# A change to a kernel

A Trainium2 kernel in raw Bass. Each change is traced through the code before it is run; then its result is given, and at the end why.

## The inputs

The reference program's inputs, by name, type and shape:

~~~text
x: float32 [2, 1024, 256]
ctx_1024: float32 [2, 77, 256]
fside_1x16xSxS2_0: float32 [1, 16, 1024, 77]
mask_Bx1x1xS2_ff0: float32 [2, 1, 1, 77]
L0_attn_Wq: float32 [256, 256]
L0_attn_Wk: float32 [256, 256]
L0_attn_Wv: float32 [256, 256]
L0_attn_Wff: float32 [256, 256]
L0_attn_bff: float32 [256]
L0_xattn_Wq: float32 [256, 1024]
L0_xattn_Wk: float32 [256, 1024]
L0_xattn_Wv: float32 [256, 1024]
L0_xattn_Wo: float32 [1024, 256]
L0_xattn_bo: float32 [256]
L0_ffn_ln_g: float32 [256]
L0_ffn_ln_b: float32 [256]
L0_ffn_attn_w: float32 [256, 256]
L0_ffn_attn_b: float32 [256]
L0_ffn_gate_w: float32 [256, 8]
L0_ffn_w1: float32 [8, 256, 1024]
L0_ffn_b1: float32 [8, 1024]
L0_ffn_w2: float32 [8, 1024, 256]
L0_ffn_b2: float32 [8, 256]
L0_ffn_next_w: float32 [256, 256]
L0_ffn_next_b: float32 [256]
L1_attn_adj_rows: int32 [32768]
L1_attn_adj_cols: int32 [32768]
L1_attn_adj_vals: float32 [32768]
L1_attn_wq: float32 [256, 64]
L1_attn_wk: float32 [256, 64]
L1_attn_wv_w: float32 [256, 256]
L1_attn_wv_b: float32 [256]
L1_attn_qkv_w: float32 [256, 1536]
L1_attn_out_w: float32 [512, 256]
L1_attn_out_b: float32 [256]
L1_attn_conv_w: float32 [8, 1, 33, 1]
L1_xattn_Wq: float32 [256, 1024]
L1_xattn_Wk: float32 [256, 1024]
L1_xattn_Wv: float32 [256, 1024]
L1_xattn_Wo: float32 [1024, 256]
L1_ffn_Wg: float32 [8, 256, 256]
L1_ffn_Wu: float32 [8, 256, 256]
L1_ffn_Wd: float32 [8, 256, 256]
L1_ffn_Wr: float32 [256, 8]
L1_ffn_temperature: float32 [1]
~~~

## The kernel

This version passes the check below. Parts that the changes do not touch are left out, as marked.

~~~python
from contextlib import ExitStack
import numpy as np
import concourse.bass as bass
from concourse import mybir
F32 = mybir.dt.float32
F32R = mybir.dt.float32r
BF16 = mybir.dt.bfloat16
I32 = mybir.dt.int32
ALU = mybir.AluOpType
ACT = mybir.ActivationFunctionType
AX = mybir.AxisListType.X
class Signal:
    def __init__(self, sem, raised=0):
        self.sem, self.raised, self.base, self.step = sem, raised, raised, 1
    def up(self):
        self.raised += self.step
        return self.sem, self.step
    def take(self, step):
        self.base, self.step = self.raised, step
        return self
    @property
    def count(self):
        return (self.raised - self.base) // self.step
class Engine:
    def __init__(self, e, order):
        self.e, self.order, self.passed = e, order, {}
    def wait_ge(self, signal, n):
        self.wait_value(signal, signal.base + n * signal.step)
    def wait_value(self, signal, value):
        if value > self.passed.get(signal.sem.name, 0):
            self.passed[signal.sem.name] = value
            self.e.wait_ge(signal.sem, value)
    def step(self, ins, signal=None):
        signal = signal or self.order
        ins.then_inc(*signal.up())
        self.wait_ge(signal, signal.count)
    def mark(self, ins):
        ins.then_inc(*self.order.up())
        return self.order.count
class Kernel:
    def __init__(self, nc, ctx, A):
        self.nc, self.ctx, self.A = nc, ctx, A
        self.idle = [Signal(ctx.enter_context(nc.semaphore(f"s{i}"))) for i in range(150)]
        self.taken = []
        orders = [self.lasting() for _ in range(5)]
        self.pe, self.dve, self.act, self.pool, self.sp = [
            Engine(e, o) for e, o in zip((nc.tensor, nc.vector, nc.scalar, nc.gpsimd, nc.sync), orders)]
        self.orders = orders
        self.ends = []
    def lasting(self, step=1):
        return self.idle.pop(0).take(step)
    def semaphore_for(self, step=1):
        s = self.idle.pop(0).take(step)
        self.taken.append(s)
        return s
    def signals(self, n, step=1):
        return [self.semaphore_for(step) for _ in range(n)]
    def landing(self):
        return self.semaphore_for(16)
    def close(self):
        self.ends = [(s, s.raised) for s in self.taken + self.orders]
        self.idle += self.taken
        self.taken = []
    def behind(self, engine):
        for s, value in self.ends:
            engine.wait_value(s, value)
    def run(self, block, tensor, vector, scalar, gpsimd, sync):
        block.tensor(tensor)
        block.vector(vector)
        block.scalar(scalar)
        block.gpsimd(gpsimd)
        block.sync(sync)
        self.close()
    def sb(self, c, name, shape, dt=F32):
        return c.enter_context(self.nc.sbuf_tensor(name, shape, dt))
def mm(pe, o, l, r, first=True, last=True):
    return pe.e.matmul(o, l, r, start=first, stop=last, skip_group_check=True)
def tt(v, o, a, b, op):
    return v.e.tensor_tensor(o, a, b, op)
def ts(v, o, a, s1, s2, op0, op1):
    if op1 is None:
        return v.e.tensor_scalar(o, a, s1, None, op0)
    return v.e.tensor_scalar(o, a, s1, s2, op0, op1)
def sst(v, o, a, s, b, op0, op1):
    return v.e.scalar_tensor_tensor(out=o, in0=a, scalar=s, in1=b, op0=op0, op1=op1)
def red(v, o, i, op):
    return v.e.tensor_reduce(o, i, AX, op)
def raw(ap):
    return ap.bitcast(F32) if ap.dtype == F32R else ap
def dma(q, o, i):
    return q.e.dma_start(raw(o), raw(i))
def numbered(jobs):
    n, out = {}, {}
    for job in jobs:
        n[job[0]] = out[job] = n.get(job[0], 0) + 1
    return out
class Edges:
    NB = 4
    LOTS = 64
    def __init__(self, K, c):
        self.K = K
        nc, sb = K.nc, K.sb
        self.adj = nc.dram_tensor("adj", [1024 * 1024 + 128, 1], F32, kind="Internal").ap()
        self.kdram = nc.dram_tensor("adj_key", [256, 128], F32, kind="Internal").ap()
# ... lines 105 to 149 left out
    def parts_dve(self, v, bank):
# ... lines 151 to 161 left out
        v.step(tt(v, self.GP[:, :], self.GP[:, :], self.PL[:, 2:4], ALU.mult))
        v.e.tensor_copy(self.VP[:, :, 3:5], self.GP[:, :].unsqueeze(1).broadcast_to([128, 256, 2])).then_inc(*self.vp_dve.up())
        v.step(ts(v, self.TH[:, 0:1], self.GP[:, 0:1], 1.5, 2.0 ** -66, ALU.mult, ALU.max))
        ins = ts(v, self.PL[:, 2:3], self.PL[:, 2:3], 2.0 ** 100, None, ALU.mult, None)
        v.step(ins)
        v.step(sst(v, self.TH[:, 1:2], self.GP[:, 1:2], 1.5, self.PL[:, 2:3], ALU.mult, ALU.add))
    def setup_pe(self, pe, ident, bank):
        pe.wait_ge(self.key_dve, 1)
        for i in range(2):
            pe.e.transpose(bank[:, 128 * i:128 * i + 128], self.EL[:, i, :], ident)
        for i in range(2):
            ins = pe.e.transpose(bank[:, 256 + 128 * i:384 + 128 * i], self.EV[:, i, :], ident)
        ins.then_inc(*self.turn_pe.up())
    def places_pool(self, g):
        g.step(g.e.iota(self.PL[:, 0:1], [[0, 1]], base=0, channel_multiplier=1,
                        allow_small_or_imprecise_dtypes=True))
        g.step(g.e.iota(self.own[:, :], [[0, 1]], base=1024 * 1024, channel_multiplier=1,
                        allow_small_or_imprecise_dtypes=True), self.consts)
    def powers_dve(self, v):
        log4 = 1.3862943611198906
        v.wait_ge(self.consts, 1)
        ts(v, self.GP[:, 0:1], self.PL[:, 0:1], -log4, 31 * log4, ALU.mult, ALU.add)
        ins = ts(v, self.GP[:, 1:2], self.PL[:, 0:1], -log4, 95 * log4, ALU.mult, ALU.add)
        v.step(ins)
        ts(v, self.GP[:, :], self.GP[:, :], 31 * log4, None, ALU.min, None).then_inc(*self.place_dve.up())
    def powers_act(self, s):
        s.wait_ge(self.place_dve, 1)
        s.e.activation(self.GP[:, :], self.GP[:, :], ACT.Exp).then_inc(*self.power_act.up())
    def edges_sp(self, sp):
        A = self.K.A
        for d, n in ((self.ER, "L1_attn_adj_rows"), (self.EC, "L1_attn_adj_cols"), (self.EV, "L1_attn_adj_vals")):
            dma(sp, d[:, :, :], A[n].rearrange("(a p e) -> p a e", p=128, e=128)).then_inc(*self.edges_in.up())
    def setup_sp(self, sp):
        sp.wait_ge(self.key_dve, 1)
        dma(sp, self.kdram.rearrange("(a p) e -> p a e", p=128), self.EL[:, :, :]).then_inc(*self.key_out.up())
        self.load_sp(sp, 0)
        self.load_sp(sp, 1)
    def load_sp(self, sp, i):
        src = self.kdram[self.NB * i:self.NB * i + self.NB, :].rearrange("a e -> (a e)").rearrange("(o n) -> o n", o=1)
        sp.wait_ge(self.key_out, 1)
        if i > 1:
            sp.wait_ge(self.equal_dve, i - 1)
        dma(sp, self.KR[:, i % 2, :, :].rearrange("p a e -> p (a e)"),
            src.broadcast_to([128, self.NB * 128])).then_inc(*self.keys_in[i % 2].up())
    def step_sp(self, sp, i):
        if i + 2 < self.LOTS:
            self.load_sp(sp, i + 2)
    def equal(self, v, i):
        NB = self.NB
        v.wait_ge(self.keys_in[i % 2], i // 2 + 1)
        v.wait_ge(self.kc_dve, 1)
        if i > 1:
            v.wait_ge(self.sum_pe, i - 1)
        tt(v, self.EQ[:, i % 2, :, :], self.KR[:, i % 2, :, :],
           self.KC[:, NB * i:NB * i + NB].unsqueeze(2).broadcast_to([128, NB, 128]), ALU.is_equal).then_inc(*self.equal_dve.up())
    def step_dve(self, v, i, bank):
        if i < self.LOTS:
# ... lines 219 to 235 left out
    def step_pe(self, pe, i, bank):
        k, NB = i - 1, self.NB
        pe.wait_ge(self.equal_dve, k + 1)
        pe.wait_ge(self.vp_dve, 1)
        for j in range(NB):
            ins = mm(pe, bank[:, 5 * j:5 * j + 5], self.EQ[:, k % 2, j, :], self.VP[:, NB * k + j, :])
        ins.then_inc(*self.sum_pe.up())
    def zero_sp(self, sp, i):
        sp.wait_ge(self.zero_pool, 1)
        dma(sp, self.adj[0:1024 * 1024, :].rearrange("(a p k n) o -> a p k (n o)", p=128, k=8, n=256)[i],
            self.zt[:, :].unsqueeze(1).broadcast_to([128, 8, 256])).then_inc(*self.zero_out.up())
        if i == 3:
            dma(sp, self.adj[1024 * 1024:1024 * 1024 + 128, :], self.zt[:, 0:1]).then_inc(*self.zero_out.up())
    def send(self, g, n=1, lots=4):
        for _ in range(n):
            k = self.sent
            if k < 256 and k // 64 < lots:
                self.sent += 1
                g.wait_ge(self.ready_dve, k // 64 + 1)
                g.wait_ge(self.zero_out, 5)
                if k:
                    g.wait_ge(self.added[(k - 1) % 2], (k - 1) // 2 + 1)
                g.e.indirect_dma_start(self.adj, bass.IndirectOffsetOnAxis(ap=self.IXE[:, k:k + 1], axis=0),
                                       self.EE[:, k:k + 1], None,
                                       compute_op=ALU.add).then_inc(*self.added[k % 2].up())
def transposed(K, pe, src, k, bk, done):
    pe.e.transpose(K.bank(bk)[:, 0:128], src[:, k, 0:128], K.ident[:, :])
    pe.e.transpose(K.bank(bk)[:, 128:256], src[:, k, 128:256], K.ident[:, :]).then_inc(*done.up())
def halves(ap):
    return ap.rearrange("p (c n) -> p c n", c=2)
def norm_dve(K, v, k, src, dst, var_dve, sd_act, done):
    st = K.stt[:, k % 4, :]
    v.step(v.e.bn_stats(st[:, 0:6], src))
    v.e.bn_aggr(st[:, 6:8], st[:, 0:6]).then_inc(*var_dve.up())
    v.wait_ge(sd_act, var_dve.count)
    v.step(v.e.reciprocal(st[:, 8:9], st[:, 9:10]))
    v.e.tensor_scalar(dst, src, st[:, 6:7], st[:, 8:9], ALU.subtract, ALU.mult).then_inc(*done.up())
def norm_act(K, s, k, n, var_dve, sd_act):
    st = K.stt[:, k % 4, :]
    s.wait_ge(var_dve, n)
    s.e.activation(st[:, 9:10], st[:, 7:8], ACT.Sqrt, bias=K.epsc[:, 0:1]).then_inc(*sd_act.up())
def stats_dve(K, v, var_dve, sd_act, before):
    SA = K.SA
    for i in range(16):
        before(i)
        ins = v.e.bn_stats(SA[:, i, 0:6], K.X[:, i, :])
    v.step(ins)
    for i in range(16):
        ins = v.e.bn_aggr(SA[:, i, 6:8], SA[:, i, 0:6])
    ins.then_inc(*var_dve.up())
    v.wait_ge(sd_act, var_dve.count)
    v.step(v.e.reciprocal(SA[:, :, 8], SA[:, :, 9]))
def stats_act(K, s, n, var_dve, sd_act):
    s.wait_ge(var_dve, n)
    s.e.activation(K.SA[:, :, 9], K.SA[:, :, 7], ACT.Sqrt, bias=K.epsc[:, 0:1]).then_inc(*sd_act.up())
def standard(K, v, i, dst):
    return v.e.tensor_scalar(dst, K.X[:, i, :], K.SA[:, i, 6:7], K.SA[:, i, 8:9], ALU.subtract, ALU.mult)
def stage_a(K, block):
    A, X, XT, ident, bank = K.A, K.X, K.XT, K.ident, K.bank
    pe, v, s, g, sp = K.pe, K.dve, K.act, K.pool, K.sp
    c = ExitStack()
    sb = K.sb
    NP = 7
    PB = [sb(c, f"a_P{i}", [128, 2, 512]) for i in range(NP)]
    OU = [sb(c, f"a_OU{i}", [128, 512]) for i in range(2)]
    RB = [sb(c, f"a_RB{i}", [128, 512]) for i in range(2)]
    SQ = sb(c, "a_SQ", [128, 16])
    RQ = sb(c, "a_RQ", [128, 16])
    QS = [sb(c, f"a_QS{i}", [128, 2, 1024], F32R) for i in range(3)]
    KS = [sb(c, f"a_KS{i}", [128, 2, 1024], F32R) for i in range(3)]
    HL = [sb(c, f"a_{n}", [128, 1024], F32R) for n in ("QH", "QL", "KH", "KL")]
    VA = sb(c, "a_VA", [128, 8, 16, 32])
    OT = sb(c, "a_OT", [128, 4, 1024])
    WL = [sb(c, f"a_{n}", [128, 2, 256]) for n in ("WQL", "WKL")]
    WP = [sb(c, f"a_{n}", [128, 2, 256]) for n in ("WQ", "WK")]
    WV = sb(c, "a_WV", [128, 2, 256])
    WF = sb(c, "a_WF", [128, 4, 256])
    sel = sb(c, "a_sel", [128, 128])
    MX = sb(c, "a_MX", [128, 2, 2, 2, 4, 2])
    MM = sb(c, "a_MM", [128, 16])
    MT = sb(c, "a_MT", [16, 2, 128], F32R)
    mdram = K.nc.dram_tensor("a_m", [2, 16, 128], F32R, kind="Internal").ap()
    sdram = K.nc.dram_tensor("a_s", [4, 512], F32, kind="Internal").ap()
    rdram = K.nc.dram_tensor("a_r", [128, 16], F32, kind="Internal").ap()
    x_in = [K.landing() for _ in range(4)]
    wq_in, wk_in, wv_in, wf_in, bf_in = [K.landing() for _ in range(5)]
    stack_in = [K.landing() for _ in range(3)]
    m_out = [K.landing() for _ in range(2)]
    m_in = [K.landing() for _ in range(2)]
    s_out, s_in, r_out, r_in = [K.landing() for _ in range(4)]
    ident_pool, eps_pool, sel_pool, ones_pool, va_pool, wf_pool, ot_pool, wp_dve = K.signals(8)
    fill = K.signals(3)
    xt_pe, xt_act, prep_pe, prep_act, prep_dve, prepv_pe, prepv_act = K.signals(7)
    smax_pe, smax_dve, mrow_dve, mrow_pe, mt_dve, st_pe, st_act, pv_pe = K.signals(8)
    ou_act, sel_pe, rb_dve, rq_dve, out_pe, out_dve, var_dve, sd_act, norm_done, xn_pe, xn_act = K.signals(11)
    E = K.edges
    U = [(b, g4, qh) for b in range(2) for g4 in range(4) for qh in range(2)]
    def schedule():
        for i in range(8):
            yield "xt", i
        for half in range(2):
            for which in range(2):
                yield "prep", 0, 0, half, which
        yield "stack", 0
        yield "stack", 1
        for kt in range(8):
            yield "prep_v", 0, kt
        yield "edges",
        for i in range(8, 16):
            yield "xt", i
        yield "parts",
        late = {}
        for u, b, gi in ((0, 0, 1), (3, 1, 0), (7, 1, 1)):
            for q in range(4):
# ... lines 350 to 359 left out
            late.setdefault(divmod(8 * 16 + 17 + 2 * i, 16), []).append(("turn", i))
        step = 0
        for j in range(16):
            yield "s", 0, j
        yield "row", 0
        yield "m", 0
        for j in range(10):
            yield "s", 1, j
        yield "wf",
        for u in range(16):
            for n in range(16):
                yield "st", u, n, 0
                if n < 6 and u + 1 < 16:
                    yield "s", u + 1, n + 10
                if n >= 6 and u + 2 < 16:
                    yield "s", u + 2, n - 6
                if n == 5 and u + 1 < 16:
                    yield "row", u + 1
                yield "st", u, n, 1
                if n == 8 and u + 1 < 16:
                    yield "m", u + 1
                if n == 1 and u:
                    yield "pv", u - 1, 3
                    yield "turn_ou", u - 1
                if n in (5, 9, 13):
                    yield "pv", u, n // 4 - 1
                yield from late.get((u, n), ())
                if u:
                    if n == 3:
                        yield "spread", u - 1
                    if n == 6:
                        yield "recip", u - 1
                    if n == 14:
                        yield "scale", u - 1
                if n % 4 == 3 and step <= 64:
                    yield "edge", step
                    step += 1
                if n % 2 == 1:
                    yield "send", u, n
        yield "pv", 15, 3
        yield "turn_ou", 15
        yield "scale", 15
        while step <= 64:
            yield "edge", step
            step += 1
        for i in range(9):
            if i < 8:
                yield "out", 1, i
            if i:
                yield "turn", 7 + i
    jobs = list(schedule())
    nth = numbered(jobs)
    place, couples, singles = {}, 0, 0
    for job in jobs:
        if job[0] in ("s", "prep", "edges", "m", "out") or job[0] == "edge" and job[1] or job == ("scale", 15):
            place[job] = 2 * (couples % 2)
            couples += 1
        elif job[0] in ("st", "xt", "prep_v", "turn"):
# ... lines 418 to 425 left out
    def stacked(b, gi):
        k = 4 * b + 2 * gi
        return [(stack_in[i % 3], 12 * (i // 3 + 1)) for i in (k - 2, k - 1) if i >= 0]
    def tensor(_):
        free = {}
        def bank_free(bk):
            if bk in free:
                pe.wait_ge(*free[bk])
        for job in jobs:
# ... lines 435 to 443 left out
            elif kind == "prep":
                b, gi, half, which = a
                W = WP[which]
# ... lines 447 to 449 left out
                pe.wait_ge(xt_act, 8 * b + 4 * half + 4)
                mm(pe, bank(bk), W[:, 0, gi * 128:gi * 128 + 128], XT[:, 0, src], True, False)
                mm(pe, bank(bk), W[:, 1, gi * 128:gi * 128 + 128], XT[:, 1, src], False, True).then_inc(*prep_pe.up())
                free[bk] = (prep_dve, nth[job])
            elif kind == "prep_v":
# ... lines 455 to 458 left out
                pe.wait_ge(xt_act, 8 * (b + 1))
                mm(pe, bank(bk)[:, 0:256], XT[:, 0, src], WV[:, 0, :], True, False)
                mm(pe, bank(bk)[:, 0:256], XT[:, 1, src], WV[:, 1, :], False, True).then_inc(*prepv_pe.up())
                free[bk] = (prepv_act, nth[job])
            elif kind == "edges":
# ... lines 464 to 470 left out
            elif kind == "s":
                u, j = a
                b, g4, qh = U[u]
                kh, j = divmod(j, 8)
                cc, qt = divmod(j, 4)
                k = 4 * b + g4
                pe.wait_ge(stack_in[k % 3], 12 * (k // 3 + 1))
                bank_free(bk)
                for e in range(2):
                    rows = slice(64 * e, 64 * e + 48)
                    ins = mm(pe, bank(bk + e), QS[k % 3][rows, cc, qh * 512 + qt * 128:qh * 512 + qt * 128 + 128],
                             KS[k % 3][rows, cc, 512 * kh:512 * kh + 512])
                ins.then_inc(*smax_pe.up())
# ... lines 484 to 490 left out
            elif kind == "st":
                u, n, e = a
                b, g4, qh = U[u]
                kt, cc = divmod(n, 2)
                k = 4 * b + g4
                pe.wait_ge(m_in[u % 2], 2 * (u // 2 + 1))
                bank_free(bk)
                rows = slice(64 * e, 64 * e + 64)
                mm(pe, bank(bk), KS[k % 3][rows, cc, kt * 128:kt * 128 + 128],
                   QS[k % 3][rows, cc, qh * 512:qh * 512 + 512]).then_inc(*st_pe.up())
                free[bk] = (st_act, nth[job])
            elif kind == "pv":
                u, q = a
                b, g4, qh = U[u]
                pe.wait_ge(st_act, 2 * (16 * u + 4 * q + 4))
                pe.wait_ge(prepv_act, 8 * b + 2 * q + 2)
                if q == 0:
                    bank_free(7)
                for kt in (2 * q, 2 * q + 1):
                    for j in range(4):
                        e, cc = divmod(j, 2)
                        ins = mm(pe, bank(7)[32 * j:32 * j + 32, :], VA[:, kt, 4 * g4 + j, :],
                                 PB[(16 * u + 2 * kt + cc) % NP][:, e, :], kt == 0, kt == 7)
                ins.then_inc(*pv_pe.up())
                free[7] = (ou_act, u + 1)
            elif job == ("scale", 15):
                pe.wait_ge(ou_act, 16)
                bank_free(bk)
                pe.wait_ge(sel_pool, 1)
                mm(pe, bank(bk), sel[:, :], OU[1][:, :]).then_inc(*sel_pe.up())
                free[bk] = (rb_dve, 1)
            elif kind == "out":
                b, i = a
                pe.wait_ge(ot_pool, 8 * (b + 1))
                pe.wait_ge(wf_in, 4)
                bank_free(bk)
                for g4 in range(4):
                    ins = mm(pe, bank(bk)[:, 0:256], OT[:, g4, i * 128:i * 128 + 128], WF[:, g4, :], g4 == 0, g4 == 3)
                ins.then_inc(*out_pe.up())
                free[bk] = (out_dve, nth[job])
            elif kind == "turn":
                i, = a
                bank_free(bk)
                pe.wait_ge(norm_done, i + 1)
                transposed(K, pe, X, i, bk, xn_pe)
                free[bk] = (xn_act, i + 1)
    def vector(_):
        for i in range(2):
            v.e.memset(KS[i][:, :, :].bitcast(F32), 1.0)
            v.e.memset(QS[i][:, :, :].bitcast(F32), 0.0).then_inc(*fill[i].up())
        for i, landed in enumerate((wq_in, wk_in)):
            v.wait_ge(landed, 1)
# ... lines 543 to 547 left out
        for job in jobs:
            kind, *a = job
            bk = place.get(job)
            if kind == "prep":
                b, gi, half, which = a
                H, L = HL[2 * which], HL[2 * which + 1]
# ... lines 554 to 604 left out
    def stack(q, k, which):
        i = k % 3
        q.wait_ge(prep_dve, 4 * (k // 2 + 1))
        q.wait_ge(fill[i], 1)
        if k > 2:
            q.wait_ge(st_pe, 32 * (2 * k - 4))
        S, parts = ((QS, (0, 1, 0)), (KS, (2, 2, 3)))[which]
        for e in range(2):
            rows = slice(64 * (k % 2) + 32 * e, 64 * (k % 2) + 32 * e + 32)
            for r, l in enumerate(parts):
                dma(q, S[i][64 * e + 16 * r:64 * e + 16 * r + 16, :, :], HL[l][rows, :]).then_inc(*stack_in[i].up())
# ... lines 616 to 654 left out
                if t >= NP:
                    s.wait_ge(pv_pe, (t - NP) // 4 + 1)
                s.e.activation(PB[t % NP][:, e, :], bank(bk), ACT.Exp, scale=1.0 / 16).then_inc(*st_act.up())
            elif kind == "turn_ou":
                u, = a
                s.wait_ge(pv_pe, 4 * (u + 1))
                if u > 1:
                    s.wait_ge(s_out, 4 * (u - 1))
                    s.wait_ge(ot_pool, u - 1)
                s.e.copy(OU[u % 2][:, :], bank(7)).then_inc(*ou_act.up())
            elif kind == "out":
                norm_act(K, s, nth[job] - 1, nth[job], var_dve, sd_act)
    def gpsimd(_):
        g.step(g.e.memset(ident[:, :], 0.0))
        g.step(g.e.affine_select(out=ident[:, :], in_=ident[:, :], compare_op=ALU.not_equal, fill=1.0, base=0,
                                 pattern=[[-1, 128]], channel_multiplier=1), ident_pool)
        E.places_pool(g)
        g.step(g.e.memset(K.epsc[:, :], 1e-5), eps_pool)
        g.step(g.e.memset(VA[:, :, :, :], 1.0), va_pool)
        g.step(g.e.memset(KS[2][:, :, :].bitcast(F32), 1.0))
        g.step(g.e.memset(QS[2][:, :, :].bitcast(F32), 0.0), fill[2])
        g.step(g.e.memset(K.onesf[:, :], 1.0), ones_pool)
        g.step(g.e.memset(sel[:, :], 0.0))
        g.step(g.e.affine_select(out=sel[:, :].rearrange("p (a b) -> p a b", a=4),
                                 in_=sel[:, :].rearrange("p (a b) -> p a b", a=4),
                                 compare_op=ALU.not_equal, fill=1.0, base=-16, pattern=[[-32, 4], [0, 32]],
                                 channel_multiplier=1), sel_pool)
        for job in jobs:
            kind, *a = job
            if kind == "wf":
                g.step(g.e.memset(WF[:, :, :], 0.0), wf_pool)
            elif kind == "zero":
                if a[0] == 0:
                    g.step(g.e.memset(E.zt[:, :], 0.0), E.zero_pool)
            elif kind == "send":
                E.send(g, 1, lots[job])
            elif kind == "scale":
                u, = a
                b, g4, qh = U[u]
                if u < 15:
                    g.wait_ge(r_in, 4 * (u + 1))
                else:
                    g.wait_ge(rb_dve, 1)
                if b:
                    g.wait_ge(out_pe, 8)
                g.wait_ge(ou_act, u + 1)
                g.step(tt(g, OT[:, g4, qh * 512:qh * 512 + 512], OU[u % 2][:, :], RB[u % 2][:, :], ALU.mult), ot_pool)
    def sync(_):
        def load_x(i):
            dma(sp, X[:, 4 * i:4 * i + 4, :],
                A["x"].rearrange("b (t p) d -> p (b t) d", p=128)[:, 4 * i:4 * i + 4, :]).then_inc(*x_in[i].up())
        def load(n, W, landed):
            dma(sp, W[:, :, :], A[n].rearrange("(c p) n -> p c n", p=128)).then_inc(*landed.up())
# ... lines 708 to 715 left out
        for job in jobs:
# ... lines 717 to 727 left out
            elif kind == "wf":
# ... lines 729 to 732 left out
                dma(sp, K.ZB[:, :],
                    A["L0_attn_bff"].rearrange("(o d) -> o d", o=1).broadcast_to([128, 256])).then_inc(*bf_in.up())
            elif kind == "m":
                u, = a
                b, g4, qh = U[u]
                sp.wait_ge(mt_dve, u + 1)
                dma(sp, mdram[u % 2], MT[:, u % 2, :]).then_inc(*m_out[u % 2].up())
                sp.wait_ge(m_out[u % 2], u // 2 + 1)
                for e in range(2):
                    dma(sp, QS[(4 * b + g4) % 3][64 * e + 48:64 * e + 49, :, qh * 512:qh * 512 + 512],
                        mdram[u % 2][8 * e:8 * e + 8, :].rearrange("(o c t) q -> o c (t q)", o=1, c=2)).then_inc(
                        *m_in[u % 2].up())
# ... lines 745 to 753 left out
            elif kind == "recip":
# ... lines 755 to 760 left out
                for j in range(4):
                    dma(sp, RB[u % 2][32 * j:32 * j + 32, :],
                        rdram[32 * j:32 * j + 32, :].rearrange("p k -> (p k)").rearrange("(o n) -> o n", o=1).broadcast_to(
                            [32, 512])).then_inc(*r_in.up())
    K.run(block, tensor, vector, scalar, gpsimd, sync)
    c.close()
def context(K, block):
    pe, v, sp = K.pe, K.dve, K.sp
    CX = K.LS[0:77, 0:2, :]
    cx_in, ct_pe, ct_dve = K.landing(), K.semaphore_for(), K.semaphore_for()
    def sync(_):
        K.behind(sp)
        dma(sp, CX, K.A["ctx_1024"].rearrange("b s d -> s b d")).then_inc(*cx_in.up())
    def tensor(_):
        K.behind(pe)
        pe.wait_ge(cx_in, 1)
        for b in range(2):
            if b:
                pe.wait_ge(ct_dve, b)
            for k in range(2):
                ins = pe.e.transpose(K.bank(7)[:, k * 77:k * 77 + 77], CX[:, b, 128 * k:128 * k + 128], K.ident[0:77, 0:77])
            ins.then_inc(*ct_pe.up())
    def vector(_):
        K.behind(v)
        for b in range(2):
            v.wait_ge(ct_pe, b + 1)
            v.e.tensor_copy(K.CT[:, :, 77 * b:77 * b + 77], halves(K.bank(7)[:, 0:154])).then_inc(*ct_dve.up())
    return tensor, vector, sync, ct_dve
def stage_ctx(K, block, pre, scale, names, first):
    A, X, XT, CT, bank = K.A, K.X, K.XT, K.CT, K.bank
    pe, v, s, g, sp = K.pe, K.dve, K.act, K.pool, K.sp
    E = K.edges
    c = ExitStack()
    sb = K.sb
    if first:
        YY = sb(c, "b_YY", [128, 4, 256])
    else:
        FB = [sb(c, f"g_FB{i}", [128, 16, 77]) for i in range(2)]
        BM = [sb(c, f"g_BM{i}", [128, 16, 77]) for i in range(2)]
        MB = sb(c, "g_MB", [128, 2, 77])
    WQ = sb(c, pre + "WQ", [128, 2, 1024])
    WK = sb(c, pre + "WK", [128, 2, 1024])
    WV = sb(c, pre + "WV", [128, 2, 1024])
    WO = sb(c, pre + "WO", [128, 8, 256])
    KT = sb(c, pre + "KT", [128, 2, 8, 154])
    VC = sb(c, pre + "VC", [77, 2, 1024])
    QB = [sb(c, pre + f"QB{i}", [128, 8, 256]) for i in range(2)]
    SS = [sb(c, pre + f"SS{i}", [128, 16, 77]) for i in range(3)]
    PT = [sb(c, pre + f"PT{i}", [77, 16, 256]) for i in range(2)]
    OT = [sb(c, pre + f"OT{i}", [128, 8, 256]) for i in range(2)]
# ... lines 811 to 853 left out
    def scored(i):
        return [bank(bk)[:, 0:77 * (gr.stop - gr.start)].rearrange("p (h n) -> p h n", n=77) for bk, gr in enumerate(groups)]
    def tensor(_):
# ... lines 857 to 860 left out
        def bank_free(bk):
            if bk in free:
                pe.wait_ge(*free[bk])
        if first:
            pe.wait_ge(ct_dve, 2)
        for job in jobs:
            kind, *a = job
            if kind == "k":
# ... lines 869 to 871 left out
                bank_free(bk)
                mm(pe, bank(bk)[:, 0:154], WK[:, 0, p * 128:p * 128 + 128], CT[:, 0, :], True, False)
                mm(pe, bank(bk)[:, 0:154], WK[:, 1, p * 128:p * 128 + 128], CT[:, 1, :], False, True).then_inc(*kp_pe.up())
                free[bk] = (kp_dve, p + 1)
            elif kind == "v":
# ... lines 877 to 879 left out
                bank_free(bk)
                mm(pe, bank(bk)[0:77, :], CT[:, 0, 77 * b:77 * b + 77], WV[:, 0, 512 * h:512 * h + 512], True, False)
                mm(pe, bank(bk)[0:77, :], CT[:, 1, 77 * b:77 * b + 77], WV[:, 1, 512 * h:512 * h + 512], False,
                   True).then_inc(*vp_pe.up())
                free[bk] = (vp_act, nth[job])
            elif kind == "q":
# ... lines 886 to 889 left out
                bank_free(bk)
                mm(pe, o, WQ[:, 0, p * 128:p * 128 + 128], XT[:, 0, j * 256:j * 256 + 256], True, False)
                mm(pe, o, WQ[:, 1, p * 128:p * 128 + 128], XT[:, 1, j * 256:j * 256 + 256], False, True).then_inc(*q_pe.up())
                free[bk] = (q_act, nth[job])
            elif kind == "scores":
# ... lines 895 to 947 left out
    def vector(_):
# ... lines 949 to 951 left out
        for job in jobs:
# ... lines 953 to 961 left out
            elif kind == "scores":
# ... lines 963 to 968 left out
                if first:
# ... lines 970 to 973 left out
                    for bk, gr in enumerate(groups):
                        tt(v, ss[:, gr, :], ps[bk], m[:, gr].unsqueeze(2).broadcast_to([128, gr.stop - gr.start, 77]),
                           ALU.subtract).then_inc(*sub_dve.up())
                    v.wait_ge(exp_act, i + 1)
                else:
# ... lines 979 to 983 left out
                    v.step(red(v, m, ss, ALU.max))
                    tt(v, ss, ss, m.unsqueeze(2).broadcast_to([128, 16, 77]), ALU.subtract).then_inc(*s_dve.up())
                    v.wait_ge(exp_act, i + 1)
                v.step(red(v, s_, ss, ALU.add))
                v.step(v.e.reciprocal(r_, s_))
                tt(v, ss, ss, r_.unsqueeze(2).broadcast_to([128, 16, 77]), ALU.mult).then_inc(*p_dve.up())
            elif kind == "turn":
                i, = a
# ... lines 992 to 1055 left out
    def gpsimd(_):
        K.behind(g)
        g.step(g.e.memset(KT[:, :, :, :], 0.0), kt_fill)
        for job in jobs:
# ... lines 1060 to 1062 left out
            elif kind == "scores" and not first:
# ... lines 1064 to 1066 left out
                if i > 1:
                    g.wait_ge(sub_dve, 3 * (i - 1))
                g.step(tt(g, BM[i % 2][:, :, :], FB[i % 2][:, :, :], MB[:, i // 8, :].unsqueeze(1).broadcast_to([128, 16, 77]),
                   ALU.add), bm_pool)
    def sync(_):
# ... lines 1072 to 1074 left out
        if first:
            dma(sp, K.ZB[:, :], A["L0_xattn_bo"].rearrange("(o d) -> o d", o=1).broadcast_to([128, 256])).then_inc(*bo_in.up())
        else:
            dma(sp, MB[:, :, :], A["mask_Bx1x1xS2_ff0"].rearrange("b o u s -> (o u) b s").broadcast_to(
                [128, 2, 77])).then_inc(*mask_in.up())
        for n, W, landed in ((names[1], WK, wk_in), (names[0], WQ, wq_in), (names[2], WV, wv_in), (names[3], WO, wo_in)):
# ... lines 1081 to 1089 left out
def stage_c(K, block):
    A, X, XT, ident, bank = K.A, K.X, K.XT, K.ident, K.bank
    pe, v, s, g, sp = K.pe, K.dve, K.act, K.pool, K.sp
    E = K.edges
    c = ExitStack()
    sb = K.sb
    NP = 5
    QH = [sb(c, f"c_QH{i}", [128, 512], F32R) for i in range(3)]
    QL = [sb(c, f"c_QL{i}", [128, 512], F32R) for i in range(3)]
    KH = [sb(c, f"c_KH{i}", [128, 1024], F32R) for i in range(2)]
    KL = [sb(c, f"c_KL{i}", [128, 1024], F32R) for i in range(2)]
    MR = [sb(c, f"c_MR{i}", [128, 512], F32R) for i in range(3)]
    ON = sb(c, "c_ON", [128, 128], F32R)
    VV = sb(c, "c_VV", [128, 8, 1024])
    OT = sb(c, "c_OT", [128, 8, 1024])
    PB = [sb(c, f"c_P{i}", [128, 2, 512]) for i in range(NP)]
    AC = [sb(c, f"c_AC{i}", [128, 2, 512]) for i in range(2)]
    SR = sb(c, "c_SR", [128, 512])
    SQ = sb(c, "c_SQ", [128, 8])
    RQ = sb(c, "c_RQ", [128, 8])
    RB = [sb(c, f"c_RB{i}", [128, 512]) for i in range(2)]
    WQ = sb(c, "c_WQ", [128, 2, 1024])
    WK = sb(c, "c_WK", [128, 2, 1024])
    WV = sb(c, "c_WV", [128, 2, 1024])
    WO = sb(c, "c_WO", [128, 8, 256])
    MX = sb(c, "c_MX", [128, 2, 2, 4, 2])
    MM = sb(c, "c_MM", [128, 8])
    MT = sb(c, "c_MT", [8, 2, 128], F32R)
    mdram = K.nc.dram_tensor("c_m", [2, 8, 128], F32R, kind="Internal").ap()
    sdram = K.nc.dram_tensor("c_s", [2, 512], F32, kind="Internal").ap()
    rdram = K.nc.dram_tensor("c_r", [128, 8], F32, kind="Internal").ap()
# ... lines 1121 to 1123 left out
    s_out, s_in, r_out, r_in = [K.landing() for _ in range(4)]
    fill_pool = K.semaphore_for()
    k_pe, kh_act, kl_dve, q_pe, qh_act, ql_dve = K.signals(6)
    smax_pe, smax_dve, mrow_dve, mrow_pe, mt_dve = K.signals(5)
# ... lines 1128 to 1130 left out
    W = 32
    def direct(w):
        return w % 16 == 15
# ... lines 1134 to 1200 left out
    def chained(w):
        return w + 1 - (w + 1) // 16
    def added(t):
        return 7 * (t // 8) + max(t % 8, 1)
    def tensor(_):
        K.behind(pe)
        free = {}
        def bank_free(bk):
            if bk in free:
                pe.wait_ge(*free[bk])
        for job in jobs:
            kind, *a = job
            if kind == "prep_k":
# ... lines 1214 to 1218 left out
                mm(pe, bank(7), WK[:, 0, p * 128:p * 128 + 128], XT[:, 0, src], True, False)
                mm(pe, bank(7), WK[:, 1, p * 128:p * 128 + 128], XT[:, 1, src], False, True).then_inc(*k_pe.up())
                free[7] = (kl_dve, nth[job])
            elif kind == "prep_q":
# ... lines 1223 to 1228 left out
                mm(pe, bank(7), WQ[:, 0, p * 128:p * 128 + 128], XT[:, 0, src], True, False)
                mm(pe, bank(7), WQ[:, 1, p * 128:p * 128 + 128], XT[:, 1, src], False, True).then_inc(*q_pe.up())
                free[7] = (ql_dve, w + 1)
            elif kind == "s":
                w, j = a
                P = w // 2
# ... lines 1235 to 1296 left out
            elif kind == "prep_v":
# ... lines 1298 to 1301 left out
                for h in range(2):
                    bk = 2 + 2 * (kt % 2) + h
                    bank_free(bk)
                    mm(pe, bank(bk), xk[:, 0, :], WV[:, 0, 512 * h:512 * h + 512], True, False)
                    mm(pe, bank(bk), xk[:, 1, :], WV[:, 1, 512 * h:512 * h + 512], False, True).then_inc(*v_pe.up())
                    free[bk] = (v_dve if h else v_act, nth[job])
            elif kind == "out":
# ... lines 1309 to 1396 left out
    def scalar(_):
        K.behind(s)
        for job in jobs:
# ... lines 1400 to 1423 left out
            elif kind == "turn_ou":
# ... lines 1425 to 1428 left out
                if b:
                    s.wait_ge(wo_pe, 8)
                s.e.copy(OT[:, p, qh * 512:qh * 512 + 512], bank(6)).then_inc(*ou_act.up())
            elif kind == "sum" and not direct(a[0]):
                w, = a
# ... lines 1434 to 1490 left out
        def load(name, W, landed):
            dma(sp, W, A[name].rearrange("(c p) n -> p c n", p=128)).then_inc(*landed.up())
# ... lines 1493 to 1532 left out
def row(K, name, n=256):
    return K.A[name].rearrange("(o d) -> o d", o=1).broadcast_to([128, n])
def stage_f(K, block):
    A, X, XT, bank = K.A, K.X, K.XT, K.bank
    pe, v, s, g, sp = K.pe, K.dve, K.act, K.pool, K.sp
    c = ExitStack()
    sb = K.sb
    GT = sb(c, "f_GT", [128, 2, 2048])
    AW = sb(c, "f_AW", [128, 2, 256])
    NW = sb(c, "f_NW", [128, 2, 256])
    AB = sb(c, "f_AB", [128, 256])
    NBB = sb(c, "f_NB", [128, 256])
    W1 = [sb(c, f"f_W1{i}", [128, 2, 1024]) for i in range(2)]
    W2 = [sb(c, f"f_W2{i}", [128, 8, 256]) for i in range(2)]
    HT = [sb(c, f"f_HT{i}", [128, 8, 256]) for i in range(2)]
    YT = [sb(c, f"f_YT{i}", [128, 2, 256]) for i in range(2)]
    TM = sb(c, "f_TM", [128, 4, 256])
    CR = sb(c, "f_CR", [84, 128])
    CC = sb(c, "f_CC", [128, 84])
# ... lines 1552 to 1559 left out
    def tensor(_):
# ... lines 1561 to 1563 left out
        for i in range(19):
# ... lines 1565 to 1569 left out
            if 1 <= i < 17:
# ... lines 1571 to 1576 left out
                mm(pe, bank(bk)[:, 0:256], XT[:, 0, 128 * t:128 * t + 128], AW[:, 0, :], True, False)
                mm(pe, bank(bk)[:, 0:256], XT[:, 1, 128 * t:128 * t + 128], AW[:, 1, :], False, True).then_inc(*a_pe.up())
            if i >= 3:
                t = i - 3
# ... lines 1581 to 1703 left out
    def gpsimd(_):
        K.behind(g)
    def sync(_):
        K.behind(sp)
        def load(name, W, landed):
            dma(sp, W, A[name].rearrange("(c p) n -> p c n", p=128)).then_inc(*landed.up())
# ... lines 1710 to 1725 left out
def stage_d(K, block):
    A, X, XT, bank = K.A, K.X, K.XT, K.bank
# ... lines 1728 to 1730 left out
    sb = K.sb
    QT = sb(c, "d_QT", [128, 4, 1024])
    KT = sb(c, "d_KT", [128, 4, 1024])
    VV = sb(c, "d_VV", [128, 8, 512])
    EN = sb(c, "d_EN", [128, 16, 256])
    VB = sb(c, "d_VB", [128, 16, 256])
    al = sb(c, "d_al", [128, 8])
    VBB = sb(c, "d_VBB", [128, 256])
    OBB = sb(c, "d_OBB", [128, 256])
    c2 = ExitStack()
    WA = sb(c2, "d_WA", [128, 2, 1536])
    WOUT = sb(c2, "d_WOUT", [128, 4, 256])
    WVW = sb(c2, "d_WVW", [128, 2, 256])
    WQE = sb(c2, "d_WQE", [128, 2, 64])
    WKE = sb(c2, "d_WKE", [128, 2, 64])
    TT = sb(c2, "d_TT", [128, 8, 160])
    AJ = sb(c2, "d_AJ", [128, 3, 1024])
    XL = sb(c2, "d_XL", [128, 2, 128])
    QL = sb(c2, "d_QL", [128, 4, 128])
    KL = sb(c2, "d_KL", [128, 4, 128])
    A2 = sb(c2, "d_A2", [128, 8, 64])
    sm = sb(c2, "d_sm", [128, 3, 8])
    RM = sb(c2, "d_RM", [128, 4])
    R1 = sb(c2, "d_R1", [1, 4])
    I4 = sb(c2, "d_I4", [128, 4, 128])
    M = {n: sb(c2, "d_M" + n, [128, 4, 128]) for n in ("A", "AT", "z", "zT", "xz", "xzT", "t")}
# ... lines 1757 to 1761 left out
    SS = sb(c2, "d_SS", [128, 2, 8, 64])
    s1 = sb(c2, "d_s1", [128, 2, 3, 8])
    AR = sb(c2, "d_AR", [128, 8])
    r_ = sb(c2, "d_r", [128, 8])
    A1T = EN[:, :, :].rearrange("p (a b) n -> p a (b n)", a=4)
    OT = QT
    ET = KT[:, 0:2, :]
    QE = VV[0:64, 0:2, :].rearrange("p a n -> p (a n)")
    KE = VV[0:64, 2:4, :].rearrange("p a n -> p (a n)")
# ... lines 1771 to 1789 left out
        kind, i, half = back[n]
# ... lines 1791 to 1806 left out
    def back_act(n):
        kind, i, half = back[n]
        if kind == "b":
            return
        s.wait_ge(bg_pe, n + 1)
        if kind == "v":
            s.e.copy(VV[:, i, :], bank(back_bank[n])).then_inc(*vv_act.up())
        elif kind == "k":
            s.e.activation(KT[:, i, 512 * half:512 * half + 512], bank(back_bank[n]), ACT.Copy, scale=1.0).then_inc(*kt_act.up())
        else:
            s.e.activation(QT[:, i, 512 * half:512 * half + 512], bank(back_bank[n]), ACT.Copy, scale=0.125).then_inc(*qt_act.up())
    def back_dve(n):
        kind, i, half = back[n]
        if kind != "b":
            return
        v.wait_ge(bg_pe, n + 1)
        v.wait_ge(rows_in, 2)
        tt(v, VB[:, i, :], bank(back_bank[n])[:, 0:256], VBB[:, :], ALU.add).then_inc(*vb_dve.up())
    def product(bk, l, r, done):
        for p in range(4):
            ins = mm(pe, bank(bk)[:, 128 * p:128 * p + 128], M[l][:, p, :], M[r][:, p, :])
        ins.then_inc(*done.up())
# ... lines 1829 to 1934 left out
        def rows1(i):
            b0 = (0, 5)[i % 2]
            pe.wait_ge(qt_act, 8)
            if i < 2:
                pe.wait_ge(e3_act, 4)
            else:
                pe.wait_ge(s1_dve, i - 1)
            for h in range(8):
                r = 64 * (h % 2)
                ins = mm(pe, bank(b0 + h % 2)[:, 64 * (h // 2):64 * (h // 2) + 64], QT[r:r + 64, h // 2, 128 * i:128 * i + 128],
                         KL[r:r + 64, h // 2, 0:64])
            ins.then_inc(*r1_pe.up())
        def turn1(i):
            bk, k = 2 + i % 2, i % 2
            pe.wait_ge(p1_dve, i + 1)
            if i > 1:
                pe.wait_ge(a1_act, i - 1)
            else:
                pe.wait_ge(t3_act if i else t3_dve, 4)
            for p in range(4):
                ins = pe.e.transpose(bank(bk)[:, 128 * p:128 * p + 128], SS[:, k, 2 * p:2 * p + 2, :], K.ident[:, :])
            ins.then_inc(*t1_pe.up())
# ... lines 1957 to 2035 left out
    def vector(_):
# ... lines 2037 to 2041 left out
        v.step(red(v, sm[:, 0, :], ps, ALU.max))
        tt(v, a2, ps, sm[:, 0, :].unsqueeze(2).broadcast_to([128, 8, 64]), ALU.subtract).then_inc(*a2s_dve.up())
        v.wait_ge(a2e_act, 1)
        v.step(red(v, sm[:, 1, :], a2, ALU.add))
        v.step(v.e.reciprocal(sm[:, 2, :], sm[:, 1, :]))
        tt(v, a2, a2, sm[:, 2, :].unsqueeze(2).broadcast_to([128, 8, 64]), ALU.mult).then_inc(*a2_dve.up())
        v.wait_ge(a2_dve, 1)
        v.step(red(v, sm[:, 1, :], a2, ALU.add))
# ... lines 2050 to 2091 left out
        def rows3(p):
            v.wait_ge(r3_pe, 4 * (p + 1))
            v.e.reduce_max(s3[:, p, 0:1], bank((0, 5)[p % 2], 2), AX, negate=True).then_inc(*m3_dve.up())
            v.wait_ge(e3_act, p + 1)
            v.e.reciprocal(s3[:, p, 2:3], s3[:, p, 1:2]).then_inc(*r3_dve.up())
        def values3(p):
            v.wait_ge(t3_pe, 2 * p + 1)
            if p > 1:
                v.wait_ge(w3_pe, p - 1)
            v.e.tensor_copy(P3T[:, p % 2, 0:4, :], bv[2]).then_inc(*t3_dve.up())
            v.wait_ge(w3_pe, p + 1)
            v.wait_ge(r3_dve, p + 1)
            ts(v, W3[:, p, :], bank(4)[:, 0:64], s3[:, p, 2:3], None, ALU.mult, None).then_inc(*w3_dve.up())
# ... lines 2105 to 2109 left out
        for i in range(8):
# ... lines 2111 to 2120 left out
            tt(v, sv[:, :, 0, :], ps[0], mv[:, :, 0].unsqueeze(2).broadcast_to([128, 4, 64]), ALU.subtract)
            tt(v, sv[:, :, 1, :], ps[1], mv[:, :, 1].unsqueeze(2).broadcast_to([128, 4, 64]), ALU.subtract).then_inc(*s1_dve.up())
            v.wait_ge(e1_act, i + 1)
            v.step(red(v, s1[:, k, 1, :], ss, ALU.add))
            v.step(v.e.reciprocal(s1[:, k, 2, :], s1[:, k, 1, :]))
            tt(v, ss, ss, s1[:, k, 2, :].unsqueeze(2).broadcast_to([128, 8, 64]), ALU.mult).then_inc(*p1_dve.up())
        v.wait_ge(w2_pe, 1)
        v.e.tensor_copy(W2[:, :, :], bank(4)[:, 0:256].rearrange("p (a n) -> p a n", a=4)).then_inc(*w2_dve.up())
# ... lines 2129 to 2212 left out
    def gpsimd(_):
        K.behind(g)
        for p in range(4):
            g.step(g.e.tensor_copy(I4[:, p, :], K.ident[:, :]), i4_pool)
        g.step(g.e.memset(M["A"][:, :, :], 0.0), fill_pool)
        for i in range(8):
            g.wait_ge(eb_dve, i + 1)
            g.wait_ge(o_pe, 8)
            g.step(tt(g, EN[:, 8 + i, :], K.LS[:, i % 4, :], X[:, 8 + i, :], ALU.add), en_pool)
# ... lines 2222 to 2227 left out
        def load(name, W, landed):
            dma(sp, W, A[name].rearrange("(c p) n -> p c n", p=128)).then_inc(*landed.up())
# ... lines 2230 to 2244 left out
def stage_gate(K, block, EN, VB, al):
    X, XT, bank = K.X, K.XT, K.bank
    pe, v, s, g, sp = K.pe, K.dve, K.act, K.pool, K.sp
    c = ExitStack()
    SG = K.sb(c, "d_SG", [128, 4, 256])
    XLm = K.sb(c, "d_XLm", [128, 4, 256])
    xl_dve, sig_act, sq_act, dif_pool, p_dve, mix_dve, var_dve, sd_act, x_dve, xt_pe, xt_act = K.signals(11)
    def tensor(_):
        K.behind(pe)
        for i in range(16):
            pe.wait_ge(x_dve, i + 1)
            if i > 3:
                pe.wait_ge(xt_act, i - 3)
            transposed(K, pe, X, i, 2 + i % 4, xt_pe)
# ... lines 2259 to 2287 left out
    def gpsimd(_):
        K.behind(g)
        for i in range(16):
            g.wait_ge(sig_act, i + 1)
            g.step(tt(g, XLm[:, i % 4, :], XLm[:, i % 4, :], EN[:, i, :], ALU.subtract), dif_pool)
    def sync(_):
        K.behind(sp)
    K.run(block, tensor, vector, scalar, gpsimd, sync)
    c.close()
def stage_h(K, block, out):
    A, X, XT, bank = K.A, K.X, K.XT, K.bank
    pe, v, s, g, sp = K.pe, K.dve, K.act, K.pool, K.sp
    c = ExitStack()
    sb = K.sb
    WG = [sb(c, f"h_WG{i}", [128, 2, 256]) for i in range(2)]
    WU = [sb(c, f"h_WU{i}", [128, 2, 256]) for i in range(2)]
    WD = [sb(c, f"h_WD{i}", [128, 2, 256]) for i in range(2)]
    XH = sb(c, "h_XH", [128, 2, 2048], F32R)
    XLo = sb(c, "h_XL", [128, 2, 2048], F32R)
    WH = [sb(c, f"h_WH{i}", [128, 2, 2, 256], F32R) for i in range(2)]
    WL = [sb(c, f"h_WL{i}", [128, 2, 2, 256], F32R) for i in range(2)]
    WR = sb(c, "h_WR", [128, 2, 8])
    TE = sb(c, "h_TE", [128, 2])
    R = {n: sb(c, "h_" + n, [128, 16, 8]) for n in ("inh", "dist", "w", "fb", "z", "rank")}
    R8 = [sb(c, f"h_R8{i}", [128, 16, 8, 8]) for i in range(2)]
    LT = sb(c, "h_LT", [128, 8, 8])
    rs = sb(c, "h_rs", [128, 2, 16])
    SL = sb(c, "h_SL", [128, 2, 512])
    HT = [sb(c, f"h_HT{i}", [128, 2, 512]) for i in range(2)]
# ... lines 2317 to 2321 left out
    CENTER, LOWER, UPPER = float(np.exp(-1.0)), float(0.5 - np.log(4.0 / 3.0)), 0.5
    jobs = [(e, tb) for e in range(8) for tb in range(4)]
    def r3(n):
        return R[n][:, :, :]
# ... lines 2326 to 2359 left out
    def split_dve(e):
        for i, W in ((0, WG), (1, WU)):
            v.wait_ge(wh_act, 2 * e + i + 1)
            tt(v, WL[e % 2][:, i, :, :], W[e % 2][:, :, :], WH[e % 2][:, i, :, :].bitcast(F32), ALU.subtract).then_inc(*wl_dve.up())
    def split_act(e):
        for i, W in ((0, WG), (1, WU)):
            s.wait_ge(w_in[e % 2], 3 * (e // 2 + 1))
            if e > 1:
                s.wait_ge(up_pe, 16 * (e - 1))
            s.e.copy(WH[e % 2][:, i, :, :], W[e % 2][:, :, :]).then_inc(*wh_act.up())
    def share(n, k):
        v.step(red(v, rs[:, k, :], r3(n), ALU.add))
        v.step(ts(v, rs[:, k, :], rs[:, k, :], 1e-8, None, ALU.max, None))
        v.step(v.e.reciprocal(rs[:, k, :], rs[:, k, :]))
        return tt(v, r3(n), r3(n), rs[:, k, :].unsqueeze(2).broadcast_to([128, 16, 8]), ALU.mult)
# ... lines 2375 to 2457 left out
    def gpsimd(_):
        K.behind(g)
        g.step(g.e.memset(LT[:, :, :], 0.0))
        g.step(g.e.affine_select(out=LT[:, :, :], in_=LT[:, :, :], compare_op=ALU.is_ge, fill=1.0, base=0, pattern=[[-1, 8], [1, 8]],
                          channel_multiplier=0), lt_pool)
    def sync(_):
        K.behind(sp)
        dma(sp, WR[:, :, :], A["L1_ffn_Wr"].rearrange("(c p) n -> p c n", p=128)).then_inc(*wr_in.up())
        dma(sp, TE[:, 0:1], A["L1_ffn_temperature"].rearrange("(o d) -> o d", o=1).broadcast_to([128, 1])).then_inc(*te_in.up())
        for e in range(8):
            if e > 1:
# ... lines 2469 to 2479 left out
def build(nc, A, out):
    with ExitStack() as ctx:
        K = Kernel(nc, ctx, A)
        PS = ctx.enter_context(nc.psum_tensor("PS", [128, 4096], F32))
        K.bank = lambda i, n=1: PS[:, 512 * i:512 * (i + n)]
        K.X = K.sb(ctx, "X", [128, 16, 256])
        K.XT = K.sb(ctx, "XT", [128, 2, 2048])
        K.ident = K.sb(ctx, "ident", [128, 128])
        K.epsc = K.sb(ctx, "epsc", [128, 1])
        K.onesf = K.sb(ctx, "onesf", [128, 128])
        K.ZB = K.sb(ctx, "ZB", [128, 256])
        K.stt = K.sb(ctx, "stt", [128, 4, 16])
        K.LS = K.sb(ctx, "LS", [128, 4, 256])
        K.SA = K.sb(ctx, "SA", [128, 16, 10])
        K.CT = K.sb(ctx, "CT", [128, 2, 154])
        ectx = ExitStack()
        K.edges = Edges(K, ectx)
# ... lines 2497 to 2505 left out
_T = {"L0_attn_Wq": "L0_attn_WqT", "L0_attn_Wk": "L0_attn_WkT", "L0_attn_Wv": "L0_attn_WvT", "L0_attn_Wff": "L0_attn_WffT"}
_UNUSED = ("L0_ffn_gate_w",)
def kernel(**inputs):
# ... lines 2509 to 2512 left out
    for name in inputs:
        if name in _UNUSED:
            continue
        if name == "L1_attn_conv_w":
# ... lines 2517 to 2522 left out
            A["conv_toeplitz"] = nc.dram_tensor("in_conv", a.shape, F32, kind="ExternalInput").ap()
# ... lines 2524 to 2532 left out
        A[key] = nc.dram_tensor(f"in_{key}", a.shape, mybir.dt.from_np(a.dtype), kind="ExternalInput").ap()
    out = nc.dram_tensor("out_0", (2, 1024, 256), F32, kind="ExternalOutput").ap()
# ... lines 2535 to 2538 left out
~~~

## The check

Each version is built for the chip and then run in the instruction-level simulator with its race detector on. The run must end, and the outputs must be finite and agree with the reference within bounds. A version can fail by a data race, a semaphore race, a deadlock, NaN or inf, wrong values, a read of memory that it has not written, or a refusal by the build. The simulator fills memory that was never written with NaN and refuses most reads of bytes that still belong to an earlier tile.

## Change 1, to the kernel above

~~~diff
--- before.py
+++ after.py
@@ -311,6 +311,7 @@
     WV = sb(c, "a_WV", [128, 2, 256])
     WF = sb(c, "a_WF", [128, 4, 256])
     sel = sb(c, "a_sel", [128, 128])
+    ZR = sb(c, "a_ZR", [64, 128], F32R)
     MX = sb(c, "a_MX", [128, 2, 2, 2, 4, 2])
     MM = sb(c, "a_MM", [128, 16])
     MT = sb(c, "a_MT", [16, 2, 128], F32R)
@@ -325,6 +326,7 @@
     s_out, s_in, r_out, r_in = [K.landing() for _ in range(4)]
     ident_pool, eps_pool, sel_pool, ones_pool, va_pool, wf_pool, ot_pool, wp_dve = K.signals(8)
     fill = K.signals(3)
+    zr_pool = K.semaphore_for()
     xt_pe, xt_act, prep_pe, prep_act, prep_dve, prepv_pe, prepv_act = K.signals(7)
     smax_pe, smax_dve, mrow_dve, mrow_pe, mt_dve, st_pe, st_act, pv_pe = K.signals(8)
     ou_act, sel_pe, rb_dve, rq_dve, out_pe, out_dve, var_dve, sd_act, norm_done, xn_pe, xn_act = K.signals(11)
@@ -378,6 +380,8 @@
                 yield "st", u, n, 1
                 if n == 8 and u + 1 < 16:
                     yield "m", u + 1
+                if n != 2 and (u or n > 2):
+                    yield "warm", u, n
                 if n == 1 and u:
                     yield "pv", u - 1, 3
                     yield "turn_ou", u - 1
@@ -387,7 +391,7 @@
                 if u:
                     if n == 3:
                         yield "spread", u - 1
-                    if n == 6:
+                    if n == 8:
                         yield "recip", u - 1
                     if n == 14:
                         yield "scale", u - 1
@@ -513,6 +517,13 @@
                                  PB[(16 * u + 2 * kt + cc) % NP][:, e, :], kt == 0, kt == 7)
                 ins.then_inc(*pv_pe.up())
                 free[7] = (ou_act, u + 1)
+            elif kind == "warm":
+                u, n = a
+                b, g4, qh = U[u]
+                pe.wait_ge(zr_pool, 1)
+                if 2 < n < 6:
+                    bank_free(7)
+                mm(pe, bank(7), ZR[:, :], ZR[:, :].unsqueeze(1).broadcast_to([64, 4, 128]), 2 < n < 6, False)
             elif job == ("scale", 15):
                 pe.wait_ge(ou_act, 16)
                 bank_free(bk)
@@ -673,6 +684,7 @@
         g.step(g.e.memset(VA[:, :, :, :], 1.0), va_pool)
         g.step(g.e.memset(KS[2][:, :, :].bitcast(F32), 1.0))
         g.step(g.e.memset(QS[2][:, :, :].bitcast(F32), 0.0), fill[2])
+        g.step(g.e.memset(ZR[:, :].bitcast(F32), 0.0), zr_pool)
         g.step(g.e.memset(K.onesf[:, :], 1.0), ones_pool)
         g.step(g.e.memset(sel[:, :], 0.0))
         g.step(g.e.affine_select(out=sel[:, :].rearrange("p (a b) -> p a b", a=4),
~~~

### Trace

1. The diff, in order.
 - `ZR`, [64,128] F32R: 512 bytes per partition of SBUF.
 - `zr_pool`: one semaphore taken from `K.idle`.
 - A job `("warm", u, n)` after both `st` halves, for `n != 2 and (u or n > 2)`.
 - `recip` of u-1 moves from n = 6 to n = 8.
 - A PE branch: wait `zr_pool`; for n = 3, 4, 5 `bank_free(7)`; then a matmul of ZR by ZR into all of bank 7. Start is true for n = 3..5, stop is always false.
 - A Pool memset of ZR that raises `zr_pool`.

2. Contents of ZR. `g.step(g.e.memset(ZR[:, :].bitcast(F32), 0.0), zr_pool)` covers all 64 partitions and 128 columns. PE executes `pe.wait_ge(zr_pool, 1)` before the first read. The signal is fresh, with base equal to raised, step 1 and one increment. The neighbouring memsets have their own signals or the Pool order signal, and the Pool prologue waits on nothing from PE. No NaN source or deadlock arises here.

3. Operand legality. Stationary ZR has K = 64 and M = 128. Moving is [64,4,128] with a zero step, giving 512 columns. Output is [128,512], exactly one 2 KiB bank. Both inputs are F32R in SBUF, and K = 64 with M = 128, N = 512 is the geometry `st` already uses from row 0. Memset through an F32 bitcast is also how QS and KS are filled. The output AP is two-dimensional while the moving AP is three-dimensional, but the element counts agree at 512. The Trainium skill does not say that the dimension lists must match.

4. Does a zero matmul destroy the PV partial sum? For a middle unit u = 5, the bank 7 order on PE is:
 - n = 0: warm, start false, adds 0 to group 4.
 - n = 1: warm, start false, adds 0; then `pv 4,3` ends group 4 with kt = 6, 7; then ACT takes `turn_ou 4`.
 - n = 2: nothing.
 - n = 3, 4, 5: warm, start true, overwrites with 0.
 - n = 5, after the warm: `pv 5,0`. Each j in 0..3 starts its own 32-partition quadrant at kt = 0, then kt = 1 accumulates.
 - n = 6..15: warm, start false. `pv 5,1` and `pv 5,2` follow the warms at n = 9 and 13.
 The Trainium skill's PSUM page says that a matmul without the first flag adds where the written bit is set. After kt = 0 all four quadrants and 512 columns have it set, so each later warm adds an exact zero. The three starting warms fall wholly between groups, and the first PV of the group starts again. The values stand.

5. First and last trips. At u = 0 warms begin at n = 3 with start true, so no accumulation reads an old bank. n = 6 follows `pv 0,0`. At u = 15 the last warm is n = 15, before `pv 15,3`, which raises `pv_pe` to 64 for the final `turn_ou`. No warm follows that read.

6. Could PE write bank 7 while ACT copies it to OU? After `pv u-1,*`, `free[7] = (ou_act, u)`. `s.e.copy(OU[u % 2][:, :], bank(7)).then_inc(*ou_act.up())` supplies that count. With u = 5, warm n = 3 waits for `ou_act` 5, raised by `turn_ou 4`. Warm n = 0 and n = 1 precede the `pv 4,3` whose increment ACT needs (`pv_pe` 20). Omitting n = 2 leaves no unguarded write during the copy.

7. Is there another user of bank 7, such as `row u+1` at n = 5? PE lines 484 to 490 are left out. `row` is yielded before the n = 5 warm, which calls `bank_free(7)`, the same call `pv u,0` makes right after. If `row` records its DVE reader in `free[7]`, both are guarded. The warms at n = 3 and 4 precede `row` in the job order, and matmuls complete in program order. Printed couples use banks 0 to 3; the placement of singles is left out. A single in bank 7 between n = 6 and n = 1 would already overlap an open PV group. A check on the unclosed group left by warm n = 4 is not visible; the matmul itself passes `skip_group_check=True`.

8. Row tiles within one bank. The Trainium skill warns that two TensorE writes from different row tiles into one bank and quadrant collide. Warm occupies rows 0..63. The PV matmuls use all 128 rows, so they share rows with warm and cannot run beside it. The row-64 `st` half can overlap a warm, but it writes its own `bank(bk)`, which PV's standing accumulation requires to differ from 7. Warm next to warm uses the same row tile. No conflict is seen.

9. Does the earlier wait at n = 3 close a cycle? PE now waits at (u,3) for `ou_act` u. ACT's `turn_ou u-1` is at (u,1) and needs `pv_pe` 4u, then `s_out` and `ot_pool` u-2. For u = 5 that is `ot_pool` 3: scales 0, 1, 2, the last at (3,14). Its `r_in` 12 comes from recip 2, now at (3,8). All these jobs lie before (5,3), so the wait reaches backward.

10. Moving `recip`. The new order for u = 5 is `spread 4` at n = 3, `m 6` and then `recip 4` at n = 8, `scale 4` at n = 14. `m` waits on `mt_dve`, produced from `row` at n = 5, which precedes it on DVE. `scale` still follows. SQ is refilled by the next spread at (6,3), still after recip 4. The edge job at n = 7 now precedes recip on SP; `load_sp` waits `equal_dve`, raised by edge work no later in the order. Does `m` lean on a wait that recip made? Its `mdram[u % 2]` reuse is ordered through `mt_dve`: `row` follows `st` of the unit two back, which waited `m_in`. `passed` is updated in emitted order, so no wait is dropped wrongly. Lines 745 to 760 are only partly printed.

11. Release of ZR. The warms have no increment. The last one, at (15,15), is followed on PE by `pv 15,3` and the output matmuls, whose increments are in `K.ends`. Matmuls complete in order, so later writers behind those values are safe. The semaphores of this stage, about 58 here plus Edges and the five orders, stay far under 150.

12. Job tables. `numbered` gives warm its own key, tuples are unique, and warm is in neither printed `place` list. The other engines' printed chains have no catch-all that would take it. The `lots` computation is left out.

13. Space. The printed stage A tensors come to 151,488 bytes before the change, and the persistent tensors to 41,044. The Edges allocations, at lines 105 to 149, are left out, and their visible uses suggest about 20 KiB with possible aliases. The total lies near the usable 208 KiB but cannot be formed. Growth is 512 bytes; this stays a residual risk.

14. Weighing. No printed line shows a fault in values, races or waits. The riskiest new access is the starting warm at n = 3 that clears bank 7 after ACT's copy. It is closed by `bank_free(7)` on `(ou_act, u)`. The residues are SBUF room and the unseen `row` lines. The forecast is that the version passes.

Verdict before the run: it passes the check (chance of passing: 83 in 100).

### Result

The version passed the check. It also gave the right result on a Trainium2 chip.

## Why change 1 passed

A near version failed with a data race:

~~~text
RaceCondition: Single-core race (core 0)
WRITE(a_QS0) without proper synchronization with prior op READ(a_QS0) which is PE instruction #359, but this WRITE is only synchronized with PE instructions through #358. The current op is SDMA packets on HWDGE queue of SP (qSPDynamicHW) engines 0,1,2,3,4,5,6,7,8,9,10,11,12,13,14,15 (#74 on engine 0).
Prior Instruction I-591 :  PE Matmult out=[dt.float32@PS_set+3584:[[4096, 128], [1, 512]]] in=[dt.float32r@a_QS0_set:[[2048, 64], [1, 512]], dt.float32r@a_ZR_set:[[128, 64], [1, 128]]] start_tensor_calc=False stop_tensor_calc=False tile_size=(64, 128) tile_position=(0, 0) 
[cut]
~~~

From that version to this one:

~~~diff
--- before.py
+++ after.py
@@ -392,5 +392,5 @@
                     if n == 3:
                         yield "spread", u - 1
-                    if n == 6:
+                    if n == 8:
                         yield "recip", u - 1
                     if n == 14:
@@ -524,5 +524,5 @@
                 if 2 < n < 6:
                     bank_free(7)
-                mm(pe, bank(7), ZR[:, :], QS[(4 * b + g4) % 3][0:64, 0, 0:512], 2 < n < 6, False)
+                mm(pe, bank(7), ZR[:, :], ZR[:, :].unsqueeze(1).broadcast_to([64, 4, 128]), 2 < n < 6, False)
             elif job == ("scale", 15):
                 pe.wait_ge(ou_act, 16)
~~~

The warm matmul carries no `.then_inc`, so no wait can name it. It can break wherever its operand or bank is rewritten behind a count raised by an earlier matmul. The line that keeps this right is `mm(pe, bank(7), ZR[:, :], ZR[:, :].unsqueeze(1).broadcast_to([64, 4, 128]), 2 < n < 6, False)`. Both operands are `ZR`, written once before `zr_pool` and not rewritten in the printed stage.

The near version streamed `QS[(4 * b + g4) % 3][0:64, 0, 0:512]`. The message names PE #359 as a read of `a_QS0`, with the SP DMA write ordered only through #358. The likely pair is the warm of u = 1, n = 15, and the `stack` DMA of k = 3. That DMA waits `st_pe` at 32 * (2 * 3 - 4) = 64, and the second `st` at u = 1, n = 15 raises 64. The warm is the next PE instruction. The message does not name the DMA's job.

The rule comes from the message and code: a wait on one PE matmul's increment covers PE matmuls up to that one, not the next.

Bank 7 is safe for another reason. Warms at n = 3 to 5 call `bank_free(7)`, n = 2 has none, and a `pv` increment precedes each `turn_ou` read.

The trace in hindsight. The forecast was right. Step 11 decided the risk the near version exposes: it notes that the warms have no increment and that later increments cover `ZR`. Steps 4 and 6 closed the sum and the copy of bank 7. The recounts agree: `ou_act` 5, `pv_pe` 20, `ot_pool` 3, `r_in` 12, 58 semaphores, 151,488 and 41,044 bytes. The result settles the SBUF room of step 13 and the builder's acceptance of the shapes in step 3, and shows that no check refused the unclosed group in step 7. Steps 7, 8, 10, 12 and 13 rested partly on left-out lines: `row`, the singles' banks, `recip`, the other engines' chains and the Edges tensors. The correct chip run is the evidence there for hardware.

To carry over. When filler matmuls without an increment are added, check every operand's next writer: its wait must be met by an increment issued after the filler, as `st_pe` at 64 was not for `a_QS0`. A constant tile of its own avoids the question within the stage; the output bank still needs its own check.
